# A change to a kernel

A Trainium2 kernel in raw Bass. Each change is traced through the code before it is run; then its result is given, and at the end why.

## The inputs

The reference program's inputs, by name, type and shape:

~~~text
x: float32 [32, 128, 128]
ctx_1024: float32 [32, 128, 128]
g_xattn: float32 [1]
g_ffn: float32 [1]
L0_xattn_W_q: float32 [16, 128, 8]
L0_xattn_W_k: float32 [16, 128, 8]
L0_xattn_W_v: float32 [16, 128, 8]
L0_xattn_W_o: float32 [128, 128]
L0_xattn_b_o: float32 [128]
L0_ffn_W1: float32 [512, 128]
L0_ffn_b1: float32 [512]
L0_ffn_W2: float32 [128, 512]
L0_ffn_b2: float32 [128]
~~~

## The kernel

This version passes the check below.

~~~python
from contextlib import ExitStack
import concourse.bass as bass
from concourse import mybir
P = 128
D = 128
B = 32
H = 16
DK = D // H
FF = 4 * D
FC = FF // P
NPART = 3
PROD = NPART * NPART * DK
MROW = 96
QUAD = 4
UNITS = H // QUAD
PAIRS = H // 2
VW = 2 * DK + 1
BODY = 6
LEAD, LAG = 5, 3
RING = 6
FIRST, LAST = LAG, B - LEAD
LOOPS = (LAST - FIRST) // BODY
GROUP = 4
GROUPS = B // GROUP
XFIRST, XNEXT = 2, 8
LN_EPS = 1e-5
ALU = mybir.AluOpType
ACT = mybir.ActivationFunctionType
AX = mybir.AxisListType
F32 = mybir.dt.float32
BF16 = mybir.dt.bfloat16
assert (LAST - FIRST) % BODY == 0 and BODY % RING == 0
def entry(T, m):
    return m if isinstance(T, int) else T * BODY + m
def live(T, m):
    return not isinstance(T, int) or 0 <= m < B
def steps(T, m, per=1, part=None):
    part = per if part is None else part
    if isinstance(T, int):
        return 0 if m < 0 else per * m + part if m < B else per * B
    assert per * m + part >= 0
    return T * (BODY * per) + (per * m + part)
def after(eng, sem, T, m, per=1, part=None):
    value = steps(T, m, per, part)
    if not isinstance(value, int) or value > 0:
        eng.wait_ge(sem, value)
def transfers(T, m, ring, per=1):
    if isinstance(T, int):
        return 0 if m < 0 else 16 * per * (m // ring + 1)
    assert m // ring + 1 >= 0
    return T * (16 * per * (BODY // ring)) + 16 * per * (m // ring + 1)
def landed(eng, sems, T, m, per=1):
    value = transfers(T, m, len(sems), per)
    if not isinstance(value, int) or value > 0:
        eng.wait_ge(sems[m % len(sems)], value)
def periods(eng, period):
    for n in range(-LEAD, FIRST):
        period(0, n)
    with eng.Fori(0, LOOPS) as T:
        for n in range(FIRST, FIRST + BODY):
            period(T, n)
    for n in range(LAST, B + LAG):
        period(0, n)
def build(nc, x, ctxT, g_xattn, g_ffn, Wq, Wk, Wv, WoT, b_o, W1T, b1, W2T, b2, out, part_dram):
    with ExitStack() as es:
        def sb(name, shape, dt=F32):
            return es.enter_context(nc.sbuf_tensor(name, shape, dt))
        def ps(name, shape, dt=F32):
            return es.enter_context(nc.psum_tensor(name, shape, dt))
        def sem(name):
            return es.enter_context(nc.semaphore(name))
        xs = sb("xs", [P, B, D])
        ctx_sb = sb("ctx_sb", [D, RING, P])
        x2T = sb("x2T", [D, B * P])
        wq, wk, wv = sb("wq", [D, D]), sb("wk", [D, D]), sb("wv", [D, D])
        wo = sb("wo", [D, D])
        w1, w2 = sb("w1", [D, FF]), sb("w2", [P, FC * D])
        tern = sb("tern", [P, 2, FF])
        wsum = sb("wsum", [P, 2])
        wscale = sb("wscale", [P, 3, 2])
        b1_sb = sb("b1_sb", [P, FC])
        gate = sb("gate", [P, 2])
        tgate = sb("tgate", [P, 2])
        brow = sb("brow", [1, 2 * D])
        brest = sb("brest", [1, 2, 2 * D])
        bsplit = sb("bsplit", [1, NPART, 2 * D], BF16)
        bparts = sb("bparts", [NPART, 2 * D], BF16)
        ones3 = sb("ones3", [NPART, P], BF16)
        ones = sb("ones", [P, P])
        ident = sb("ident", [P, P])
        identb = sb("identb", [P, P], BF16)
        mhalf = sb("mhalf", [P, 1])
        st1 = sb("st1", [P, 2, 6])
        mv1 = sb("mv1", [P, 2, 2])
        nv1 = sb("nv1", [P, 2, 2])
        rs1 = sb("rs1", [P, 2])
        xh = sb("xh", [P, 2, D])
        xhT = sb("xhT", [D, 2, P])
        parts = sb("parts", [P, 2, 2, NPART, P], BF16)
        rest = sb("rest", [P, 2, 2, P])
        qa = sb("qa", [P, RING, H, P], BF16)
        ka = sb("ka", [P, RING, H, P], BF16)
        va = sb("va", [P, RING, PAIRS, VW])
        nmax = sb("nmax", [P, 2, H])
        nrest = sb("nrest", [P, 2, 2, H])
        npart = sb("npart", [P, 2, P // H, H], BF16)
        zeros = sb("zeros", [P, 2 * P])
        nT = sb("nT", [NPART * H, 2, P], BF16)
        probs = sb("probs", [P, 2, UNITS, QUAD * P])
        oT = sb("oT", [P, 2, 4 * P])
        rden = sb("rden", [P, 2, H])
        on = sb("on", [P, 2, D])
        onT = sb("onT", [D, 2, P])
        x2 = sb("x2", [P, 2, D])
        st2 = sb("st2", [P, 2, 6])
        mv2 = sb("mv2", [P, 2, 2])
        nv2 = sb("nv2", [P, 2, 2])
        rs2 = sb("rs2", [P, 2])
        xh2 = sb("xh2", [P, 2, D])
        hT = sb("hT", [P, 2, FC, GROUP * P])
        res = sb("res", [P, 2, GROUP, D])
        pS = [ps(f"pS{i}", [P, QUAD * P]) for i in range(2)]
        pT = [ps(f"pT{i}", [P, QUAD * P]) for i in range(2)]
        pO = ps("pO", [P, 4 * P])
        pR = ps("pR", [P, 4 * P])
        pA = ps("pA", [P, 4 * P])
        pB = ps("pB", [P, 4 * P])
        pAb = pA[:, :].bitcast(BF16)
        hbank = [pS[0], pS[1], pT[0], pT[1]]
        ybank = [pO, pR]
        x_in = [sem(f"x_in{i}") for i in range(3)]
        ctx_in = [sem(f"ctx_in{i}") for i in range(RING)]
        proj_in, w_in, small_in, bias_in = sem("proj_in"), sem("w_in"), sem("small_in"), sem("bias_in")
        parts_stored = [sem(f"parts_stored{i}") for i in range(3)]
        aug_loaded = [sem(f"aug_loaded{i}") for i in range(RING)]
        max_loaded = [sem(f"max_loaded{i}") for i in range(2)]
        out_stored = [sem(f"out_stored{i}") for i in range(2)]
        ident_zero, ident_made, identb_made, consts_made = (
            sem("ident_zero"), sem("ident_made"), sem("identb_made"), sem("consts_made"))
        pool_zero, dve_zero, krows_made = sem("pool_zero"), sem("dve_zero"), sem("krows_made")
        gates_made, bias_step, bias_split = sem("gates_made"), sem("bias_step"), sem("bias_split")
        wsum_made, wtotal_made, wstep, w_made = sem("wsum_made"), sem("wtotal_made"), sem("wstep"), sem("w_made")
        scored, keyed, pv_done = sem("scored"), sem("keyed"), sem("pv_done")
        o_turned, on_turned, wo_done = sem("o_turned"), sem("on_turned"), sem("wo_done")
        max_turned, xh_turned, projected, xh2_turned = sem("max_turned"), sem("xh_turned"), sem("projected"), sem("xh2_turned")
        reduced, bn1_done, mv1_done, stats1 = sem("reduced"), sem("bn1_done"), sem("mv1_done"), sem("stats1")
        xh_made, rest_made, rden_made, on_made = sem("xh_made"), sem("rest_made"), sem("rden_made"), sem("on_made")
        x2_made, bn2_done, mv2_done, stats2 = sem("x2_made"), sem("bn2_done"), sem("mv2_done"), sem("stats2")
        exped, max_copied, o_copied, on_copied = sem("exped"), sem("max_copied"), sem("o_copied"), sem("on_copied")
        xh_copied, v_copied, first_made, x2_kept, xh2_copied = (
            sem("xh_copied"), sem("v_copied"), sem("first_made"), sem("x2_kept"), sem("xh2_copied"))
        nsplit, max_split, rs1_made, mid_made, parts_made, rs2_made, xh2_made = (
            sem("nsplit"), sem("max_split"), sem("rs1_made"), sem("mid_made"), sem("parts_made"), sem("rs2_made"),
            sem("xh2_made"))
        hidden, gelued, y_done, res_made = sem("hidden"), sem("gelued"), sem("y_done"), sem("res_made")
        x_dram = x.rearrange("b s d -> s b d")
        out_dram = out.rearrange("(g b) s d -> g s b d", b=GROUP)
        block = es.enter_context(nc.Block())
        @block.sync
        def _(sp):
            def load_context(T, m):
                after(sp, projected, T, m - RING)
                sp.dma_start(ctx_sb[:, m % RING], ctxT[:, entry(T, m), :]).then_inc(ctx_in[m % RING], 16)
            edges = [0, XFIRST, XNEXT, B]
            for i in range(3):
                sp.dma_start(xs[:, edges[i]:edges[i + 1], :], x_dram[:, edges[i]:edges[i + 1], :]).then_inc(x_in[i], 16)
                if i == 0:
                    load_context(0, 0)
            sp.wait_ge(bias_split, 1)
            sp.dma_start(bparts[:, :], bsplit[:, :, :]).then_inc(bias_in, 16)
            sp.wait_ge(pool_zero, 1)
            sp.wait_ge(dve_zero, 1)
            def period(T, n):
                if live(T, n + LEAD) and not (isinstance(T, int) and n == -LEAD):
                    load_context(T, n + LEAD)
                m = n + LEAD - 1
                if live(T, m):
                    slot, dslot = m % 2, m % 3
                    after(sp, parts_made, T, m)
                    sp.dma_start(part_dram[dslot].rearrange("w i r s -> r (w i) s"),
                                 parts[:, slot].rearrange("p w i s -> p (w i) s")).then_inc(parts_stored[dslot], 16)
                    landed(sp, parts_stored, T, m)
                    qsrc = part_dram[dslot, 0].rearrange("i (k h) s -> (i k) (h s)", k=DK)
                    ksrc = part_dram[dslot, 1].rearrange("j (k h) s -> k j (h s)", k=DK)
                    sp.dma_start(qa[0:PROD, m % RING], qsrc.unsqueeze(1).to_broadcast([NPART * DK, NPART, H * P])
                                 ).then_inc(aug_loaded[m % RING], 16)
                    for i in range(NPART):
                        rows = slice(i * NPART * DK, (i + 1) * NPART * DK)
                        sp.dma_start(ka[rows, m % RING], ksrc).then_inc(aug_loaded[m % RING], 16)
            periods(sp, period)
            def store(T, g):
                group = g if isinstance(T, int) else T * 2 + g
                sp.wait_ge(res_made, group + 1)
                sp.dma_start(out_dram[group], res[:, g % 2]).then_inc(out_stored[g % 2], 16)
            with sp.Fori(0, GROUPS // 2) as T:
                for g in range(2):
                    store(T, g)
            for g in range(2):
                sp.wait_ge(out_stored[g], 16 * (GROUPS // 2))
        @block.gpsimd
        def _(pool):
            pool.memset(ident[:, :], 0.0).then_inc(ident_zero, 1)
            pool.wait_ge(ident_zero, 1)
            pool.affine_select(out=ident[:, :], in_=ident[:, :], compare_op=ALU.not_equal, fill=1.0, base=0,
                               pattern=[[-1, P]], channel_multiplier=1).then_inc(ident_made, 1)
            pool.memset(zeros[:, :], 0.0).then_inc(consts_made, 1)
            pool.memset(npart[:, :, :, :], 0.0).then_inc(consts_made, 1)
            pool.memset(mhalf[:, :], -0.5).then_inc(consts_made, 1)
            pool.wait_ge(consts_made, 3)
            pool.memset(qa[64:P].rearrange("p r h s -> p (r h s)").bitcast(F32), 0.0).then_inc(pool_zero, 1)
            pool.wait_ge(pool_zero, 1)
            def period(T, n):
                m = n + 1
                if live(T, m):
                    s = m % 2
                    after(pool, reduced, T, m, UNITS)
                    after(pool, max_turned, T, m - 2)
                    pool.tensor_tensor(npart[:, s, 0], nmax[:, s], zeros[:, 0:H], ALU.add).then_inc(nsplit, 1)
                    after(pool, nsplit, T, m, 4, 1)
                    pool.tensor_tensor(nrest[:, s, 0], nmax[:, s], npart[:, s, 0], ALU.subtract).then_inc(nsplit, 1)
                    after(pool, nsplit, T, m, 4, 2)
                    pool.tensor_tensor(npart[:, s, 1], nrest[:, s, 0], zeros[:, 0:H], ALU.add).then_inc(nsplit, 1)
                    after(pool, nsplit, T, m, 4, 3)
                    pool.tensor_tensor(npart[:, s, 2], nrest[:, s, 0], npart[:, s, 1], ALU.subtract
                                       ).then_inc(nsplit, 1)
                m = n + LEAD
                if live(T, m):
                    s = m % 2
                    after(pool, stats1, T, m)
                    after(pool, xh_made, T, m - 2)
                    pool.tensor_tensor(rs1[:, s:s + 1], nv1[:, s, 1:2], mhalf[:, :], ALU.pow).then_inc(rs1_made, 1)
                k = n - LAG
                if live(T, k):
                    after(pool, stats2, T, k)
                    pool.tensor_tensor(rs2[:, k % 2:k % 2 + 1], nv2[:, k % 2, 1:2], mhalf[:, :], ALU.pow
                                       ).then_inc(rs2_made, 1)
                    after(pool, rs2_made, T, k)
                m = n + LEAD - 1
                s = m % 2
                if live(T, m):
                    after(pool, rest_made, T, m)
                    pool.tensor_tensor(parts[:, s, :, 1], rest[:, s], zeros[:, :].rearrange("p (w s) -> p w s", w=2),
                                       ALU.add).then_inc(mid_made, 1)
                if live(T, k):
                    pool.tensor_scalar(xh2[:, k % 2], x2[:, k % 2], nv2[:, k % 2, 0:1], rs2[:, k % 2:k % 2 + 1],
                                       ALU.add, ALU.mult).then_inc(xh2_made, 1)
                if live(T, m):
                    after(pool, mid_made, T, m)
                    pool.tensor_tensor(parts[:, s, :, 2], rest[:, s], parts[:, s, :, 1], ALU.subtract
                                       ).then_inc(parts_made, 1)
            periods(pool, period)
        @block.scalar
        def _(act):
            for dst, src in ((wq, Wq), (wk, Wk), (wv, Wv), (wo, WoT)):
                act.dma_start(dst[:, :], src).then_inc(proj_in, 16)
            act.dma_start(gate[:, 0:1], g_xattn.partition_broadcast(P)).then_inc(small_in, 16)
            act.dma_start(gate[:, 1:2], g_ffn.partition_broadcast(P)).then_inc(small_in, 16)
            act.dma_start(brow[:, 0:D], b_o).then_inc(small_in, 16)
            act.dma_start(brow[:, D:2 * D], b2).then_inc(small_in, 16)
            act.dma_start(b1_sb[:, :], b1).then_inc(small_in, 16)
            act.dma_start(w1[:, :], W1T).then_inc(w_in, 16)
            act.dma_start(w2[:, :].rearrange("p (c d) -> p c d", c=FC), W2T).then_inc(w_in, 16)
            act.wait_ge(small_in, 16 * 5)
            act.activation(tgate[:, :], gate[:, :], ACT.Tanh).then_inc(gates_made, 1)
            act.wait_ge(dve_zero, 1)
            act.wait_ge(pool_zero, 1)
            def exp(T, n, u):
                if not live(T, n):
                    return
                after(act, keyed, T, n, UNITS, u + 1)
                after(act, pv_done, T, n - 2, 2, u // 2 + 1)
                act.activation(probs[:, n % 2, u], pT[u % 2][:, :], ACT.Exp, scale=float(DK) ** -0.5
                               ).then_inc(exped, 1)
            def period(T, n):
                exp(T, n, 0)
                exp(T, n, 1)
                m = n + 1
                if live(T, m):
                    s = m % 2
                    after(act, max_turned, T, m)
                    landed(act, max_loaded, T, m - 2)
                    act.copy(nT[:, s], pAb[0:NPART * H, 0:P]).then_inc(max_copied, 1)
                    after(act, max_copied, T, m)
                    act.dma_start(qa[MROW:MROW + NPART, m % RING], nT[:, s]).then_inc(max_loaded[s], 16)
                exp(T, n, 2)
                m = n - 1
                if live(T, m):
                    after(act, pv_done, T, m, 2)
                    after(act, o_turned, T, m - 2)
                    act.copy(oT[:, m % 2], pO[:, :]).then_inc(o_copied, 1)
                m = n - 2
                if live(T, m):
                    after(act, on_turned, T, m)
                    after(act, wo_done, T, m - 2)
                    act.copy(onT[:, m % 2], pB[:, 0:P]).then_inc(on_copied, 1)
                m = n + LEAD
                if live(T, m):
                    after(act, xh_turned, T, m)
                    after(act, projected, T, m - 2)
                    act.copy(xhT[:, m % 2], pA[:, 0:P]).then_inc(xh_copied, 1)
                exp(T, n, 3)
                m = n - LAG
                if live(T, m):
                    after(act, x2_made, T, m)
                    act.copy(xs[:, entry(T, m), :], x2[:, m % 2]).then_inc(x2_kept, 1)
                m = n + LEAD
                if live(T, m):
                    after(act, projected, T, m)
                    after(act, pv_done, T, m - RING, 2)
                    vdst = va[:, m % RING].rearrange("p (b j) w -> p b j w", b=2)
                    vsrc = pA[:, 2 * P:3 * P].rearrange("p (b r j k) -> p b r j k", b=2, r=2, j=4)
                    for r in range(2):
                        act.copy(vdst[:, :, :, r * DK:(r + 1) * DK], vsrc[:, :, r]).then_inc(v_copied, 1)
                    stored_before(act, T, m)
                    act.copy(parts[:, m % 2, :, 0], pA[:, 0:2 * P].rearrange("p (w s) -> p w s", w=2)
                             ).then_inc(first_made, 1)
                m = n - LAG
                if live(T, m):
                    after(act, xh2_turned, T, m)
                    e = entry(T, m)
                    act.copy(x2T[:, bass.ds(e * P, P)], pB[:, 0:P]).then_inc(xh2_copied, 1)
            def stored_before(eng, T, m):
                landed(eng, parts_stored, T, m - 2)
            periods(act, period)
            def gelu(T, g):
                group = g if isinstance(T, int) else T * 2 + g
                for c in range(FC):
                    act.wait_ge(hidden, group * FC + (c + 1))
                    if not isinstance(T, int) or g >= 2:
                        act.wait_ge(y_done, group - 1)
                    act.activation(hT[:, g % 2, c], hbank[c][:, :], ACT.Gelu, bias=b1_sb[:, c:c + 1]
                                   ).then_inc(gelued, 1)
            gelu(0, 0)
            gelu(0, 1)
            with act.Fori(1, GROUPS // 2) as T:
                for g in range(2):
                    gelu(T, g)
        @block.vector
        def _(dve):
            dve.memset(va[:, :, :, :], 1.0)
            dve.memset(pO[:, :], 0.0)
            dve.memset(ones3[:, :], 1.0)
            dve.memset(ones[:, :], 1.0)
            dve.memset(ka[64:P].rearrange("p r h s -> p (r h s)").bitcast(F32), 0.0).then_inc(krows_made, 1)
            dve.wait_ge(krows_made, 1)
            dve.memset(ka[MROW:MROW + NPART], 1.0).then_inc(dve_zero, 1)
            dve.wait_ge(ident_made, 1)
            dve.tensor_copy(identb[:, :], ident[:, :]).then_inc(identb_made, 1)
            def split_biases():
                dve.wait_ge(small_in, 16 * 5)
                dve.tensor_copy(bsplit[:, 0], brow[:, :]).then_inc(bias_step, 1)
                dve.wait_ge(bias_step, 1)
                dve.tensor_tensor(brest[:, 0], brow[:, :], bsplit[:, 0], ALU.subtract).then_inc(bias_step, 1)
                dve.wait_ge(bias_step, 2)
                dve.tensor_copy(bsplit[:, 1], brest[:, 0]).then_inc(bias_step, 1)
                dve.wait_ge(bias_step, 3)
                dve.tensor_tensor(bsplit[:, 2], brest[:, 0], bsplit[:, 1], ALU.subtract).then_inc(bias_split, 1)
            def weight_sums():
                dve.wait_ge(w_in, 32)
                for i, w in enumerate((w1, w2)):
                    ins = dve.tensor_reduce(wsum[:, i:i + 1], w[:, :], AX.X, ALU.add, apply_absolute_value=True)
                ins.then_inc(wsum_made, 1)
            def ternary():
                dve.wait_ge(wtotal_made, 1)
                dve.tensor_scalar(wscale[:, 0], pR[:, 0:2], 1.0 / (D * FF), 1e-8, ALU.mult, ALU.max).then_inc(wstep, 1)
                dve.wait_ge(wstep, 1)
                dve.tensor_scalar(wscale[:, 1], wscale[:, 0], 0.5, None, ALU.mult).then_inc(wstep, 1)
                dve.tensor_scalar(wscale[:, 2], wscale[:, 0], -0.5, None, ALU.mult).then_inc(wstep, 1)
                dve.wait_ge(wstep, 3)
                for i, w in enumerate((w1, w2)):
                    step = 3 + 3 * i
                    dve.tensor_scalar(tern[:, 0], w[:, :], wscale[:, 1, i:i + 1], None, ALU.is_gt).then_inc(wstep, 1)
                    dve.wait_ge(wstep, step + 1)
                    dve.scalar_tensor_tensor(out=tern[:, 1], in0=w[:, :], scalar=wscale[:, 2, i:i + 1],
                                             in1=tern[:, 0], op0=ALU.is_lt, op1=ALU.subtract).then_inc(wstep, 1)
                    dve.wait_ge(wstep, step + 2)
                    dve.tensor_tensor(tern[:, 0], w[:, :], tern[:, 1], ALU.add).then_inc(wstep, 1)
                    dve.wait_ge(wstep, step + 3)
                    dve.tensor_tensor(w[:, :], w[:, :], tern[:, 0], ALU.subtract).then_inc(w_made, 1)
                    dve.wait_ge(w_made, i + 1)
            def row_max(T, m, u):
                if not live(T, m):
                    return
                after(dve, scored, T, m, UNITS, u + 1)
                if u == 0:
                    after(dve, nsplit, T, m - 2, 4)
                dve.tensor_reduce(nmax[:, m % 2, u * QUAD:(u + 1) * QUAD],
                                  pS[u % 2][:, :].rearrange("p (h s) -> p h s", h=QUAD), AX.X, ALU.max,
                                  negate=True).then_inc(reduced, 1)
            def aggregate(T, m, st, mv, nv, agg, done):
                s = m % 2
                dve.bn_aggr(mv[:, s], st[:, s]).then_inc(agg, 1)
                after(dve, agg, T, m)
                dve.tensor_scalar(nv[:, s, 0:1], mv[:, s, 0:1], -1.0, None, ALU.mult)
                dve.tensor_scalar(nv[:, s, 1:2], mv[:, s, 1:2], LN_EPS, None, ALU.add).then_inc(done, 1)
            def period(T, n):
                row_max(T, n + 2, 0)
                m = n + LEAD - 1
                if live(T, m):
                    s = m % 2
                    after(dve, first_made, T, m)
                    after(dve, parts_made, T, m - 2)
                    dve.tensor_tensor(rest[:, s], pA[:, 0:2 * P].rearrange("p (w s) -> p w s", w=2),
                                      parts[:, s, :, 0], ALU.subtract).then_inc(rest_made, 1)
                m = n - 2
                if live(T, m):
                    s = m % 2
                    after(dve, o_turned, T, m)
                    for b in range(2):
                        den = pR[:, b * 2 * P + 2 * DK:b * 2 * P + 2 * DK + 2 * (P - DK)]
                        den = den.rearrange("p (r c) -> p r c", r=2)[:, :, 0:P - DK]
                        den = den[:, :, 0:97:32]
                        dve.reciprocal(rden[:, s, b * 8:(b + 1) * 8].rearrange("p (r j) -> p r j", r=2), den
                                       ).then_inc(rden_made, 1)
                    after(dve, rden_made, T, m, 2)
                    after(dve, on_turned, T, m - 2)
                    dve.tensor_tensor(on[:, s].rearrange("p (h k) -> p h k", h=H),
                                      pR[:, :].rearrange("p (h c) -> p h c", h=H)[:, :, 0:DK],
                                      rden[:, s].unsqueeze(2).to_broadcast([P, H, DK]), ALU.mult
                                      ).then_inc(on_made, 1)
                m = n + LEAD
                if live(T, m):
                    if isinstance(T, int) and m in (0, XFIRST, XNEXT - 1):
                        dve.wait_ge(x_in[(0, XFIRST, XNEXT - 1).index(m)], 16)
                    after(dve, rs1_made, T, m - 2)
                    dve.bn_stats(st1[:, m % 2], xs[:, entry(T, m), :]).then_inc(bn1_done, 1)
                    after(dve, bn1_done, T, m)
                row_max(T, n + 2, 1)
                if live(T, m):
                    aggregate(T, m, st1, mv1, nv1, mv1_done, stats1)
                row_max(T, n + 2, 2)
                if live(T, m):
                    after(dve, rs1_made, T, m)
                    after(dve, xh_turned, T, m - 2)
                    dve.tensor_scalar(xh[:, m % 2], xs[:, entry(T, m), :], nv1[:, m % 2, 0:1], rs1[:, m % 2:m % 2 + 1],
                                      ALU.add, ALU.mult).then_inc(xh_made, 1)
                m = n - 2
                if live(T, m):
                    s = m % 2
                    after(dve, wo_done, T, m)
                    after(dve, xh2_made, T, m - 2)
                    after(dve, x2_kept, T, m - 2)
                    dve.scalar_tensor_tensor(out=x2[:, s], in0=pB[:, 0:P], scalar=tgate[:, 0:1],
                                             in1=xs[:, entry(T, m), :], op0=ALU.mult, op1=ALU.add).then_inc(x2_made, 1)
                    after(dve, x2_made, T, m)
                    dve.bn_stats(st2[:, s], x2[:, s]).then_inc(bn2_done, 1)
                    after(dve, bn2_done, T, m)
                row_max(T, n + 2, 3)
                if live(T, m):
                    aggregate(T, m, st2, mv2, nv2, mv2_done, stats2)
                if isinstance(T, int) and n == -4:
                    split_biases()
                    weight_sums()
                if isinstance(T, int) and n == -3:
                    dve.wait_ge(gates_made, 1)
                    ternary()
            periods(dve, period)
            def residual(T, g):
                group = g if isinstance(T, int) else T * 2 + g
                dve.wait_ge(y_done, group + 1)
                if not isinstance(T, int):
                    dve.wait_ge(out_stored[g], T * 16)
                dve.scalar_tensor_tensor(out=res[:, g], in0=ybank[g][:, :].rearrange("p (b d) -> p b d", b=GROUP),
                                         scalar=tgate[:, 1:2], in1=xs[:, bass.ds(group * GROUP, GROUP), :],
                                         op0=ALU.mult, op1=ALU.add).then_inc(res_made, 1)
            dve.wait_ge(x2_kept, B)
            residual(0, 0)
            residual(0, 1)
            with dve.Fori(1, GROUPS // 2) as T:
                for g in range(2):
                    residual(T, g)
        @block.tensor
        def _(pe):
            pe.wait_ge(ident_made, 1)
            pe.wait_ge(identb_made, 1)
            pe.wait_ge(consts_made, 3)
            pe.wait_ge(dve_zero, 1)
            pe.wait_ge(proj_in, 16 * 4)
            def scores(T, n, u):
                if not live(T, n):
                    return
                if u == 0:
                    landed(pe, aug_loaded, T, n, 1 + NPART)
                after(pe, reduced, T, n if u >= 2 else n - 1, UNITS, (u - 2) % UNITS + 1)
                for j in range(QUAD):
                    h = u * QUAD + j
                    mm = pe.matmul(pS[u % 2][:, j * P:(j + 1) * P], qa[0:MROW, n % RING, h], ka[0:MROW, n % RING, h],
                                   start=True, stop=True)
                mm.then_inc(scored, 1)
            def keyed_scores(T, n, u):
                if not live(T, n):
                    return
                if u == 0:
                    landed(pe, max_loaded, T, n)
                after(pe, exped, T, n if u >= 2 else n - 1, UNITS, (u - 2) % UNITS + 1)
                for j in range(QUAD):
                    h = u * QUAD + j
                    mm = pe.matmul(pT[u % 2][:, j * P:(j + 1) * P], ka[:, n % RING, h], qa[:, n % RING, h],
                                   start=True, stop=True)
                mm.then_inc(keyed, 1)
            def probs_v(T, n, b):
                if not live(T, n):
                    return
                after(pe, exped, T, n, UNITS, 2 * b + 2)
                if b == 0:
                    after(pe, v_copied, T, n, 2)
                    after(pe, o_copied, T, n - 1)
                for j in range(4):
                    pr = probs[:, n % 2, 2 * b:2 * b + 2, j * P:(j + 1) * P]
                    mm = pe.matmul(pO[32 * j:32 * j + VW, b * 2 * P:(b + 1) * 2 * P].rearrange("p (r s) -> p r s", r=2),
                                   va[:, n % RING, 4 * b + j], pr, start=True, stop=True)
                mm.then_inc(pv_done, 1)
            def turn_o(T, n):
                if not live(T, n):
                    return
                after(pe, o_copied, T, n)
                after(pe, on_made, T, n - 1)
                for b in range(2):
                    for r in range(2):
                        at = b * 2 * P + r * (P - DK)
                        mm = pe.transpose(pR[:, at:at + P], oT[:, n % 2, (2 * b + r) * P:(2 * b + r + 1) * P], ident[:, :])
                mm.then_inc(o_turned, 1)
            def turn_on(T, n):
                if not live(T, n):
                    return
                after(pe, on_made, T, n)
                after(pe, xh2_copied, T, n - 2)
                pe.transpose(pB[:, 0:P], on[:, n % 2], ident[:, :]).then_inc(on_turned, 1)
            def project_out(T, n):
                if not live(T, n):
                    return
                after(pe, on_copied, T, n)
                if isinstance(T, int) and n == 0:
                    pe.wait_ge(bias_in, 16)
                pe.matmul(pB[:, 0:P], onT[:, n % 2], wo[:, :], start=True, stop=False)
                pe.matmul(pB[:, 0:P], ones3[:, :], bparts[:, 0:D], start=False, stop=True).then_inc(wo_done, 1)
            def turn_xh2(T, n):
                if not live(T, n):
                    return
                after(pe, xh2_made, T, n)
                after(pe, x2_made, T, n + 1)
                after(pe, xh2_copied, T, n - 1)
                pe.transpose(pB[:, 0:P], xh2[:, n % 2], ident[:, :]).then_inc(xh2_turned, 1)
            def turn_max(T, n):
                if not live(T, n):
                    return
                after(pe, nsplit, T, n, 4)
                after(pe, rest_made, T, n + 3)
                after(pe, max_copied, T, n - 1)
                pe.transpose(pAb[:, 0:P], npart[:, n % 2].rearrange("p i h -> p (i h)"), identb[:, :]
                             ).then_inc(max_turned, 1)
            def turn_xh(T, n):
                if not live(T, n):
                    return
                after(pe, xh_made, T, n)
                after(pe, rest_made, T, n - 1)
                after(pe, max_copied, T, n - 4)
                pe.transpose(pA[:, 0:P], xh[:, n % 2], ident[:, :]).then_inc(xh_turned, 1)
            def project(T, n):
                if not live(T, n):
                    return
                after(pe, xh_copied, T, n)
                landed(pe, ctx_in, T, n)
                ctx_n = ctx_sb[:, n % RING]
                pe.matmul(pA[:, 0:P], wq[:, :], xhT[:, n % 2], start=True, stop=True)
                pe.matmul(pA[:, P:2 * P], wk[:, :], ctx_n, start=True, stop=True)
                pe.matmul(pA[:, 2 * P:3 * P], ctx_n, wv[:, :], start=True, stop=True).then_inc(projected, 1)
            def period(T, n):
                scores(T, n + 2, 0)
                keyed_scores(T, n, 0)
                turn_max(T, n + 1)
                scores(T, n + 2, 1)
                keyed_scores(T, n, 1)
                probs_v(T, n - 1, 1)
                turn_on(T, n - 2)
                scores(T, n + 2, 2)
                keyed_scores(T, n, 2)
                turn_xh(T, n + LEAD)
                project_out(T, n - 2)
                scores(T, n + 2, 3)
                keyed_scores(T, n, 3)
                probs_v(T, n, 0)
                turn_o(T, n - 1)
                project(T, n + LEAD)
                turn_xh2(T, n - LAG)
                if isinstance(T, int) and n == -4:
                    pe.wait_ge(wsum_made, 1)
                    pe.matmul(pR[:, 0:2], ones[:, :], wsum[:, :], start=True, stop=True).then_inc(wtotal_made, 1)
            periods(pe, period)
            def up(T, g):
                group = g if isinstance(T, int) else T * 2 + g
                if isinstance(T, int) and g == 0:
                    pe.wait_ge(w_made, 2)
                    pe.wait_ge(reduced, B * UNITS)
                    pe.wait_ge(exped, B * UNITS)
                    pe.wait_ge(xh2_copied, B)
                    pe.wait_ge(on_made, B)
                for c in range(FC):
                    if not isinstance(T, int) or g >= 1:
                        pe.wait_ge(gelued, (group - 1) * FC + (c + 1))
                    pe.matmul(hbank[c][:, :], w1[:, c * P:(c + 1) * P], x2T[:, bass.ds(group * GROUP * P, GROUP * P)],
                              start=True, stop=True).then_inc(hidden, 1)
            def down(T, g):
                group = g if isinstance(T, int) else T * 2 + g
                pe.wait_ge(gelued, (group + 1) * FC)
                if not isinstance(T, int) or g >= 2:
                    pe.wait_ge(res_made, group - 1)
                for b in range(GROUP):
                    to = ybank[g % 2][:, b * D:(b + 1) * D]
                    for c in range(FC):
                        pe.matmul(to, hT[:, g % 2, c, b * P:(b + 1) * P], w2[:, c * D:(c + 1) * D],
                                  start=(c == 0), stop=False)
                    mm = pe.matmul(to, ones3[:, :], bparts[:, D:2 * D], start=False, stop=True)
                mm.then_inc(y_done, 1)
            up(0, 0)
            up(0, 1)
            down(0, 0)
            with pe.Fori(0, GROUPS // 2 - 1) as T:
                up(T, 2)
                down(T, 1)
                up(T, 3)
                down(T, 2)
            down(0, GROUPS - 1)
def kernel(**inputs):
    import numpy as np
    import concourse.bacc as bacc
    from concourse.bass_utils import run_bass_kernel_spmd
    a = {k: np.asarray(v) for k, v in inputs.items()}
    laid = {
        "x": a["x"],
        "ctxT": a["ctx_1024"].transpose(2, 0, 1),
        "g_xattn": a["g_xattn"], "g_ffn": a["g_ffn"],
        "Wq": a["L0_xattn_W_q"].transpose(1, 2, 0).reshape(D, D),
        "Wk": a["L0_xattn_W_k"].transpose(1, 2, 0).reshape(D, D),
        "Wv": a["L0_xattn_W_v"].transpose(1, 0, 2).reshape(D, D),
        "WoT": a["L0_xattn_W_o"].T,
        "b_o": a["L0_xattn_b_o"].reshape(1, D),
        "W1T": a["L0_ffn_W1"].T,
        "b1": a["L0_ffn_b1"].reshape(FC, P).T,
        "W2T": a["L0_ffn_W2"].T.reshape(FC, P, D).transpose(1, 0, 2),
        "b2": a["L0_ffn_b2"].reshape(1, D),
    }
    nc = bacc.Bacc("TRN2", target_bir_lowering=False, num_devices=1)
    arrays, aps = {}, []
    for name, v in laid.items():
        arrays[name] = np.ascontiguousarray(v)
        aps.append(nc.dram_tensor(name, arrays[name].shape, F32, kind="ExternalInput").ap())
    out = nc.dram_tensor("out", (B, P, D), F32, kind="ExternalOutput").ap()
    part_dram = nc.dram_tensor("part_dram", (3, 2, NPART, P, P), BF16, kind="Internal").ap()
    build(nc, *aps, out, part_dram)
    r = run_bass_kernel_spmd(nc, [arrays], core_ids=[0])
    return r.results[0]["out"]
~~~

## The check

Each version is built for the chip and then run in the instruction-level simulator with its race detector on. The run must end, and the outputs must be finite and agree with the reference within bounds. A version can fail by a data race, a semaphore race, a deadlock, NaN or inf, wrong values, a read of memory that it has not written, or a refusal by the build. The simulator fills memory that was never written with NaN and refuses most reads of bytes that still belong to an earlier tile. The race detector takes semaphore waits and drains, with what follows from them, as order. Queue order serves between TensorE's matmuls and transposes, except in the row-tile case below; on another engine it does not order a compute instruction's write after an earlier compute instruction's read, whatever the distance. It also counts as data races, when nothing orders them, two engines on one PSUM bank and 32-partition quadrant, reads included; two matmuls from different row tiles of one tiling mode into one bank and quadrant; and two Pool instructions in which different Q7 cores both read or both write the same 16 partitions, the cores being counted from each operand's start partition. A wait on an engine's compute instruction covers its earlier compute instructions. Most reads of SBUF or PSUM bytes last written under another tensor's name are refused, padding included.

## Change 1, to the kernel above

~~~diff
--- before.py
+++ after.py
@@ -38,7 +38,7 @@
     part = per if part is None else part
     if isinstance(T, int):
         return 0 if m < 0 else per * m + part if m < B else per * B
-    assert per * m + part >= 0
+    assert per * m + part > 0
     return T * (BODY * per) + (per * m + part)
 def after(eng, sem, T, m, per=1, part=None):
     value = steps(T, m, per, part)
@@ -47,7 +47,7 @@
 def transfers(T, m, ring, per=1):
     if isinstance(T, int):
         return 0 if m < 0 else 16 * per * (m // ring + 1)
-    assert m // ring + 1 >= 0
+    assert m // ring + 1 > 0
     return T * (16 * per * (BODY // ring)) + 16 * per * (m // ring + 1)
 def landed(eng, sems, T, m, per=1):
     value = transfers(T, m, len(sems), per)
@@ -291,7 +291,6 @@
                 m = n - 2
                 if live(T, m):
                     after(act, on_turned, T, m)
-                    after(act, wo_done, T, m - 2)
                     act.copy(onT[:, m % 2], pB[:, 0:P]).then_inc(on_copied, 1)
                 m = n + LEAD
                 if live(T, m):
@@ -413,7 +412,6 @@
                         dve.reciprocal(rden[:, s, b * 8:(b + 1) * 8].rearrange("p (r j) -> p r j", r=2), den
                                        ).then_inc(rden_made, 1)
                     after(dve, rden_made, T, m, 2)
-                    after(dve, on_turned, T, m - 2)
                     dve.tensor_tensor(on[:, s].rearrange("p (h k) -> p h k", h=H),
                                       pR[:, :].rearrange("p (h c) -> p h c", h=H)[:, :, 0:DK],
                                       rden[:, s].unsqueeze(2).to_broadcast([P, H, DK]), ALU.mult
@@ -438,8 +436,6 @@
                 if live(T, m):
                     s = m % 2
                     after(dve, wo_done, T, m)
-                    after(dve, xh2_made, T, m - 2)
-                    after(dve, x2_kept, T, m - 2)
                     dve.scalar_tensor_tensor(out=x2[:, s], in0=pB[:, 0:P], scalar=tgate[:, 0:1],
                                              in1=xs[:, entry(T, m), :], op0=ALU.mult, op1=ALU.add).then_inc(x2_made, 1)
                     after(dve, x2_made, T, m)
@@ -524,7 +520,10 @@
                 if not live(T, n):
                     return
                 after(pe, on_made, T, n)
-                after(pe, xh2_copied, T, n - 2)
+                if isinstance(T, int):
+                    after(pe, xh2_copied, T, n - 2)
+                else:
+                    after(pe, exped, T, n + 2, UNITS, 1)
                 pe.transpose(pB[:, 0:P], on[:, n % 2], ident[:, :]).then_inc(on_turned, 1)
             def project_out(T, n):
                 if not live(T, n):
@@ -539,7 +538,8 @@
                     return
                 after(pe, xh2_made, T, n)
                 after(pe, x2_made, T, n + 1)
-                after(pe, xh2_copied, T, n - 1)
+                if isinstance(T, int):
+                    after(pe, xh2_copied, T, n - 1)
                 pe.transpose(pB[:, 0:P], xh2[:, n % 2], ident[:, :]).then_inc(xh2_turned, 1)
             def turn_max(T, n):
                 if not live(T, n):
@@ -615,11 +615,15 @@
             up(0, 0)
             up(0, 1)
             down(0, 0)
-            with pe.Fori(0, GROUPS // 2 - 1) as T:
+            up(0, 2)
+            down(0, 1)
+            with pe.Fori(1, GROUPS // 2 - 1) as T:
+                up(T, 1)
+                down(T, 0)
                 up(T, 2)
                 down(T, 1)
-                up(T, 3)
-                down(T, 2)
+            up(0, GROUPS - 1)
+            down(0, GROUPS - 2)
             down(0, GROUPS - 1)
 def kernel(**inputs):
     import numpy as np
~~~

### Trace

1. The hunks, in order.
 - `steps` and `transfers`: the asserts for a register `T` change from `>= 0` to `> 0`.
 - ACT: the `wo_done` (m-2) wait before the write of `onT[:, m % 2]` goes.
 - DVE: the `on_turned` (m-2) wait before the write of `on[:, s]` goes.
 - DVE: the `xh2_made` and `x2_kept` (m-2) waits before the write of `x2[:, s]` go.
 - PE `turn_on` (bank `pB`): in the loop, `xh2_copied` n-2 becomes `exped`, n+2, first unit.
 - PE `turn_xh2` (`pB`): the `xh2_copied` n-1 wait stays only for an integer `T`.
 - PE feed-forward tail: `up`/`down` are re-split between straight code and `Fori(1, 3)`.

2. Do the stricter asserts stop the build? They run only with a register `T`, where n is 3..8, so n=3 decides.
 - With `per` 1, `m = -1` gives 0 and trips the assert. In the old code these were `wo_done`, `on_turned`, `xh2_made` and `x2_kept` at m-2 with m=n-2=1; `xh2_copied` in `turn_on` (1-2); and `xh2_copied` in `turn_xh2` (0-1). Each is removed or reached only with an integer `T`.
 - Among the remaining small ones: `o_turned` m-2 with m=2 gives 1; `xh2_made` in `turn_xh2(0)` gives 1; `stats2`, `rs2_made`, `x2_made`, `xh2_turned` at 0 give 1; `pv_done` and `projected` at m-RING = 8-6 = 2 are positive; `exp` asks `pv_done` at 1, value at least 3; `max_loaded` m-2 = 2; `max_copied` n-4 = 4; `nsplit` at 3.
 - In `transfers`, m is never negative there, so `m // ring + 1` is at least 1.
 No assert trips.

3. `onT` slot: may ACT's copy for m overwrite it while `project_out(m-2)` reads? ACT still does `after(act, on_turned, T, m)`. On PE, `turn_on(m)` is in period m+2 and `project_out(m-2)` in period m. For m=5: `turn_on(5)` in period 7, `project_out(3)` in period 5. A wait on a PE instruction covers its earlier ones, so the read is finished. The same holds for m=31 in the tail.

4. `on` slot: DVE writes `on[:, s]` for m while `turn_on(m-2)` may read it? `after(dve, o_turned, T, m)` remains above the reciprocals. `turn_o(m)` is in PE period m+1, `turn_on(m-2)` in period m. For m=5 these are 6 and 5. The surviving wait therefore includes the dropped one. `rden` is covered too, since `turn_on(m-2)` waited `on_made` for m-2, the last reader of that slot.

5. `x2` slot: two foreign readers of m-2 remain, Pool's `xh2` and ACT's copy into `xs`. The DVE keeps `after(dve, wo_done, T, m)`.
 - Pool: `project_out(m)` is in PE period m+2. In period m+1 PE ran `turn_xh2(m-2)`, with `after(pe, xh2_made, T, n)`. So `wo_done(m)` follows `xh2_made(m-2)`.
 - ACT: `project_out(m)` waits `on_copied(m)`, an ACT copy in period m+2. The `x2_kept(m-2)` copy is in ACT period m+1 (n - LAG = m-2), so it is earlier on that queue and covered.
 - With m=1 or 0 there is no earlier user. With m=31, n=33 `project_out(31)` waits on `on_copied(31)`, and `x2_kept(29)` belongs to ACT period 32.
 What else leaned on the dropped waits? `nv2` and `rs2` for m-2 are read by that same Pool instruction or an earlier one, so the same chain carries DVE's rewrite of `nv2`. `mv2` is rewritten by `bn_aggr`; its last readers ended with `stats2(m-2)`, which Pool waited for before `xh2_made(m-2)`. Pool's rewrite of `rs2` waits `stats2(m)`, which follows `wo_done(m)` on the DVE. PE's read of `xh2` for m-2 is in period m+1, before `wo_done(m)`. All still ordered.

6. `turn_on` in the loop writes `pB` in period n for entry n-2; the last reader is ACT's `x2T` copy for entry n-4, made at the end of ACT period n-1. The new wait is `after(pe, exped, T, n + 2, UNITS, 1)`, and with the argument n-2 that is 4n+1. `exp(T, n, 0)` is the first ACT instruction of period n, and `exped` rises only on ACT, four per period.
 - n=3: value 13, which is `exp(3, 0)`; the covered copy is `xh2_copied` for entry -1, not live. n=4: 17, covers entry 0. T=1, n=3 (absolute 9): 24+13 = 37 = 4*9+1, covers entry 5. T=3, n=8 (absolute 26): 72+33 = 105, covers entry 22.
 From n=4 on, the DVE reader of `pB`, `x2_made(n-3)`, was waited by `turn_xh2(n-4)` in period n-1; at n=3 `after(pe, on_made, T, n)` covers it, since the DVE makes `on` for entry 1 after `x2` for entry 0.

7. Can that wait block for ever? `exp(n, 0)` needs `keyed` 4n+1, from `keyed_scores(T, n, 0)`, issued in PE period n before `turn_on`, and `pv_done` from period n-2. ACT's preceding period n-1 needs `projected`, `xh2_turned` and `max_turned` from PE period n-1 at latest, and the parts stored by SP for older entries. `keyed_scores(n, 0)` needs `max_loaded(n)`, issued by ACT in period n-1. Nothing leads to PE's `turn_on` of period n. No cycle.

8. `turn_xh2(n)` in the loop, period n+3: must ACT have copied entry n-1 out of `pB`? In that same period `turn_on(n+1)` waited `exped` for period n+3, which covers ACT period n+2 and hence `xh2_copied(n-1)`. In between, `project_out(n+1)` is guarded by `on_copied`, and its DVE reader by `after(pe, x2_made, T, n + 1)`. Prologue and epilogue keep the old waits with absolute counts: at n=27, `turn_on(25)` asks for `xh2_copied` 24, right for entry 23.

9. The tail's order. Old: up0 up1 down0, then up2 down1 up3 down2, up4 down3 up5 down4, up6 down5 up7 down6, down7. New: up0 up1 down0 up2 down1; T=1: `up(T, 1)`=3, `down(T, 0)`=2, `up(T, 2)`=4, `down(T, 1)`=3; T=2: up5 down4 up6 down5; then up7 down6 down7. The sequence is identical.
 - Slots: `g % 2` in `down` is 0 for groups 2 and 4 and 1 for 3 and 5; integers 1, 6, 7 give 1, 0, 1. They match the `hT` and bank parity used by ACT and DVE.
 - Waits: `up(0, 2)` asks `gelued` 5..8; `up(T, 1)` at T=1 asks 9..12; `up(0, 7)` asks 25..28. `down(0, 1)` has no `res_made` wait, but this is the first feed-forward use of `pR`, for which the old value was 0; attention's use is closed by `pe.wait_ge(on_made, B)`. `down(T, 0)` at T=1 waits `res_made` 1, so group 0 has left `pO`; T=2 waits 3. `down(0, 6)` waits 5 (group 4 out), `down(0, 7)` waits 6 (group 5 out).
 - The register form `T * 2 + 0 - 1` already occurs in `gelu`, under the same `Fori(1, ...)` start.

10. Semaphore soundness: `exped` has a single incrementing engine in order and no clear, so 4n+1 can be met only by `exp(n, 0)`. No operand, shape, tensor or bank is new.

11. Weighing: every dropped wait follows from one that remains. The riskiest access is `turn_on` overwriting `pB` in the loop while ACT may still copy `xh2` out; it is closed by `after(pe, exped, T, n + 2, UNITS, 1)` together with ACT's own queue position. No fault was found, so the forecast is that the version passes.

Verdict before the run: it passes the check (chance of passing: 95 in 100).

### Result

The version passed the check.

## Why change 1 passed

A near version failed with a data race:

~~~text
PsumBankConflict: PSUM bank conflict (core 0): PE WRITE(pB) and the earlier Activation READ(pB) both use PSUM bank 7, partitions 0-31, and nothing orders them: the earlier instruction is Activation instruction #451 and engine PE is only synchronized with Activation instructions through #449.
Prior Instruction I-1287 : ACT TensorCopy wait:S[xh2_turned]>=29 out=[dt.float32@x2T_set+3584:[[4096, 128], [1, 128]]] in=[dt.float32@pB_set:[[512, 128], [1, 128]]]  update:S[xh2_copied]++1
[cut]
~~~

From that version to this one:

~~~diff
--- before.py
+++ after.py
@@ -521,5 +521,8 @@
                     return
                 after(pe, on_made, T, n)
-                after(pe, exped, T, n + 2, UNITS, 1)
+                if isinstance(T, int):
+                    after(pe, xh2_copied, T, n - 2)
+                else:
+                    after(pe, exped, T, n + 2, UNITS, 1)
                 pe.transpose(pB[:, 0:P], on[:, n % 2], ident[:, :]).then_inc(on_turned, 1)
             def project_out(T, n):
~~~

The place most easily broken is `turn_on`, which writes `pB` in PE period n while ACT may still be copying `xh2` for entry n-4 out of it. Inside the loop, `after(pe, exped, T, n + 2, UNITS, 1)` asks for 4n+1, which is the first `exp` of ACT period n. That follows the whole of ACT period n-1, so the copy is covered. For an integer `T`, `after(pe, xh2_copied, T, n - 2)` asks for the copy itself.

The near version used the `exped` wait everywhere. For integer `T`, `steps` returns `per * B` once m reaches B. In period 32, `turn_on(30)` therefore asks for 128, not 129. 128 is met by the last `exp` of ACT period 31, and the `x2T` copy of entry 28 comes later in that period.

The message fits: `x2T_set+3584` is 28 x 128, `xh2_turned>=29` is entry 28, and the copy is ACT #451 while PE is synchronized only through #449. The PE writer is cut off; it is likely `turn_on(30)`.

The deciding rule is from the check: two engines on one PSUM bank and quadrant need an order. The PSUM page says the same of the hardware.

The trace in hindsight. The forecast was right. Steps 6 and 8 decided it: step 6 counts the loop's `exped` values (13, 17, 37, 105) and the entries they cover, and step 8 checks that prologue and epilogue keep the counted `xh2_copied` waits. The trace did not say that the `exped` form would saturate at 128 in period 32, which the near version's run shows. The result bears out the closed doubts: the asserts of step 2, the dropped DVE and ACT waits of steps 3 to 5, the cycle question of step 7 and the re-split tail of step 9. No step rested on left-out lines. How the version behaves on a chip is not run.

To carry over. When a wait on the data's own counter is replaced by one on another counter of the same engine, check that the new count still advances in the epilogue: a value clamped at the total number of entries no longer covers instructions queued after the last increment.
